# A change to a kernel

A Trainium2 kernel in raw Bass. Each change is traced through the code before it is run; then its result is given, and at the end why.

## The inputs

From the reference program:

~~~python
kernel_name = 'mk_macaron_d2_jaxref_r8_ffe9b1'
~~~

The reference program's inputs, by name, type and shape:

~~~text
L0_attn_x: float32 [4, 1024, 128]
L0_attn_W_in: float32 [128, 1056]
L0_attn_A_log: float32 [32]
L0_attn_dt_bias: float32 [32]
L0_attn_B_norm_bias: float32 [1, 64]
L0_attn_C_norm_bias: float32 [1, 64]
L0_attn_W_out: float32 [256, 128]
L0_ffn_Wg: float32 [128, 8]
L0_ffn_bg: float32 [8]
L0_ffn_W1: float32 [8, 128, 512]
L0_ffn_b1: float32 [8, 512]
L0_ffn_W2: float32 [8, 512, 128]
L0_ffn_b2: float32 [8, 128]
L1_attn_Wq: float32 [128, 128]
L1_attn_bq: float32 [128]
L1_attn_Wk: float32 [128, 128]
L1_attn_bk: float32 [128]
L1_attn_Wv: float32 [128, 128]
L1_attn_bv: float32 [128]
L1_attn_Wo: float32 [128, 128]
L1_attn_bo: float32 [128]
L1_ffn_base_w: float32 [128, 128]
L1_ffn_base_b: float32 [128]
L1_ffn_gate_w: float32 [10, 128]
L1_ffn_lora_A: float32 [8, 16, 128]
L1_ffn_lora_B: float32 [8, 128, 16]
~~~

## The kernel

This version passes the check below. Parts that the changes do not touch are left out, as marked.

~~~python
from contextlib import ExitStack
import numpy as np
import concourse.bass as bass
from concourse import mybir
ALU = mybir.AluOpType
ACT = mybir.ActivationFunctionType
F32 = mybir.dt.float32
F16 = mybir.dt.float16
I32 = mybir.dt.int32
AX_X = mybir.AxisListType.X
P = 128
D = 128
# ... lines 13 to 30 left out
class Core:
# ... lines 32 to 77 left out
    def count(self, t, counted=None):
        tile = bass.ds(t, 1)
        self.nc.vector.bn_stats(flat(self.stats[:, tile, :]), flat(self.x[:, tile, :])).then_inc(counted or self.tiles_counted, 1)
# ... lines 81 to 110 left out
def flat(ap):
    return ap.rearrange("p a b -> p (a b)")
def select_top2(nc, chain, logits, both, left, eq, key, top, order, E, left_ready):
# ... lines 114 to 125 left out
    chain.link(v.scalar_tensor_tensor(flat(logits), flat(both), -1e30, flat(logits), ALU.mult, ALU.add))
# ... lines 127 to 184 left out
        self.core, nc = core, core.nc
# ... lines 186 to 222 left out
class Preparation:
    def __init__(self, core, ctx, w):
        self.core, self.w = core, w
# ... lines 226 to 240 left out
        self.ps = ctx.enter_context(nc.psum_tensor("prep_ps", [P, 512], F32))
# ... lines 242 to 265 left out
    def act_bias(self, act):
        act.wait_ge(self.b_turned, 1)
        self.nc.scalar.copy(self.w.b1T[:], self.ps[:, 0:self.w.E * self.w.HC]).then_inc(self.b_ready, 1)
# ... lines 269 to 311 left out
    def act_halves(self, act, ps):
# ... lines 313 to 316 left out
        for i in range(2 * self.w.E + 2):
# ... lines 318 to 320 left out
            if i >= 2:
                act.wait_ge(self.low_made, i - 1)
                s.copy(self.chunk(i - 2)[3], ps[:, i % 2, :]).then_inc(self.low_ready, 1)
# ... lines 324 to 333 left out
def moe_ffn(core, tag, w, combine, after=None):
# ... lines 335 to 346 left out
    with ExitStack() as ctx:
# ... lines 348 to 354 left out
        with ExitStack() as rctx:
# ... lines 356 to 358 left out
            yT = rsb("yT", [P, 2, GROUP * P])
# ... lines 360 to 407 left out
            with nc.Block(no_gpsimd_drain=True) as block:
# ... lines 409 to 444 left out
                def _(dve):
# ... lines 446 to 483 left out
                    link(v.scalar_tensor_tensor(flat(logits[:]), flat(mine[:, 0]), -1e30, flat(logits[:]), ALU.mult, ALU.add))
# ... lines 485 to 490 left out
                    link(v.tensor_tensor_scan(flat(runs[:]), flat(go_on[:]), flat(both[:]), 0.0, ALU.mult, ALU.add))
                    v.tensor_copy(last16[:], runs[:, :, TILES - 1:TILES].rearrange("p e t -> p (e t)")).then_inc(last_ready, 1)
                    link(v.tensor_tensor(flat(both[:]), flat(runs[:]), flat(both[:]), ALU.subtract))
# ... lines 494 to 538 left out
                def _(pe):
# ... lines 540 to 546 left out
                    def score(g):
# ... lines 548 to 550 left out
                        for j in range(GROUP):
                            ins = t.matmul(ps_l[:, g % 2, j * E:(j + 1) * E], yT[:, g % 2, j * P:(j + 1) * P], w.wg[:],
# ... lines 553 to 588 left out
                def _(act):
# ... lines 590 to 597 left out
                    for g in range(GROUPS):
                        act.wait_ge(y_ready, g + 1)
                        s.copy(y16[:, g * GROUP:(g + 1) * GROUP, 0, :], y[:, g % YR]).then_inc(high_ready, 1)
# ... lines 601 to 603 left out
                        s.copy(yT[:, g % 2, :], ps_y[:, g % 2, :]).then_inc(yT_ready, 1)
# ... lines 605 to 624 left out
        with ExitStack() as ectx:
# ... lines 626 to 644 left out
            with nc.Block(no_gpsimd_drain=True) as block:
# ... lines 646 to 656 left out
                def _(pe):
# ... lines 658 to 668 left out
                    def first_layer(i):
                        pe.wait_ge(ygT_ready, i + 1)
                        e = bass.ds(owners[i], 1)
                        for c in range(HC):
# ... lines 673 to 677 left out
                            t.matmul(o, flat(high), ygT[:, i % 2, 0], start=True, stop=False)
                            t.matmul(o, flat(high), ygT[:, i % 2, 1], start=False, stop=False)
                            ins = t.matmul(o, flat(low), ygT[:, i % 2, 0], start=False, stop=True)
# ... lines 681 to 710 left out
                def _(act):
                    s.copy(ident16[:], core.ident[:]).then_inc(ident_ready, 1)
                    s.activation(core.warm[:], core.minus_half[:, 0:1], ACT.Gelu).then_inc(core.passed, 1)
                    owners = load_owners(act)
                    def copy_turned(i):
# ... lines 716 to 718 left out
                        s.copy(ygT[:, i % 2].rearrange("p n k -> p (n k)"), ps_t[:, i % 2, 0:2 * BLK]).then_inc(ygT_ready, 1)
# ... lines 720 to 787 left out
class Uses:
    GAP = 0.1
    def __init__(self, banks, full, free, streams):
# ... lines 791 to 793 left out
        read, at, moved = [0.0] * len(banks), {name: 0 for name in streams}, {name: 0.0 for name in streams}
        while at:
# ... lines 796 to 800 left out
            if when[name] < read[b]:
                moved[name] += read[b] - when[name] + 1e-5 * (1 + list(streams).index(name))
# ... lines 803 to 806 left out
            read[b] = start + done + moved[name] + self.GAP
# ... lines 808 to 824 left out
    def wait(self, eng, key):
        n, b = divmod(self.place[key], len(self.banks))
        eng.wait_ge(self.full[b], n + 1)
        return self.banks[b]
    def read(self, ins, key):
        ins.then_inc(self.free[self.place[key] % len(self.banks)], 1)
    def wait_read(self, eng, key):
        n, b = divmod(self.place[key], len(self.banks))
        eng.wait_ge(self.free[b], n + 1)
# ... lines 834 to 892 left out
def ssm(core, tag, weights, combine):
    core.next_stage()
    nc = core.nc
    NT, H, N, R, PD = BATCH_TILES, 32, 64, 2, 8
# ... lines 897 to 903 left out
    v, s_, t_, g_ = nc.vector, nc.scalar, nc.tensor, nc.gpsimd
    with ExitStack() as ctx:
# ... lines 906 to 910 left out
        yT = sb("yT", [P, NT * P])
# ... lines 912 to 943 left out
        S = {n: sem(n) for n in names}
# ... lines 945 to 970 left out
        uses = Uses([ring[:, i, :] for i in range(4)], [sem(f"full{i}") for i in range(4)], [sem(f"free{i}") for i in range(4)], streams)
# ... lines 972 to 995 left out
        with nc.Block(no_gpsimd_drain=True) as block:
            @block.tensor
            def _(pe):
                def project(g):
# ... lines 1000 to 1005 left out
                    for j in range(GROUP):
# ... lines 1007 to 1010 left out
                        uses.written(t_.matmul(ps[:, 0:RAW], yT[:, tile_columns(g % 2 * GROUP + j)], win[:, DI + XR:DP],
                                               start=True, stop=True), ("g", g, j))
                def widen(g):
                    for k, step in widths(g):
                        yield step
                        ps = uses.take(pe, ("x", g, k))
                        for i, j in enumerate([k] if k < 4 else [2 * (k - 4), 2 * (k - 4) + 1]):
                            w = win[:, 0:512] if k < 4 else win[:, 512:768]
                            ins = t_.matmul(ps if k < 4 else ps[:, i * 256:(i + 1) * 256], yT[:, tile_columns(g % 2 * GROUP + j)], w,
                                            start=True, stop=True)
                        uses.written(ins, ("x", g, k))
                def coefficients(b):
# ... lines 1023 to 1037 left out
                    t_.matmul(ps[:, 0:256], sums[:, 5, :], flat(sm["thm"][:]), start=True, stop=False, skip_group_check=True)
                    uses.written(t_.matmul(ps[:, H:256], sums[:, 7, :], flat(sm["thx"][:, 0:NT - 1]), start=False, stop=True,
# ... lines 1040 to 1043 left out
                    vn = flat(sm["vn"][:])
# ... lines 1045 to 1095 left out
                def levels(n):
# ... lines 1097 to 1123 left out
                    t_.matmul(ps_o[2][:, DI:], flat(bct[:, n % 2, 1:2, :]), state[:, n % 2, :], start=True, stop=True,
# ... lines 1125 to 1145 left out
            def _(act):
                def project(g):
# ... lines 1148 to 1153 left out
                    for j in range(GROUP):
                        n = slice(g * GROUP + j, g * GROUP + j + 1)
                        ins = s_.activation(y[:, j, :], core.x[:, g * GROUP + j, :], ACT.Identity, bias=core.tmp1[:, n], scale=core.rstd[:, n])
# ... lines 1157 to 1161 left out
                    uses.read(s_.copy(yT[:, h * GROUP * P:(h + 1) * GROUP * P], ps), ("g", g, "y"))
                    for j in range(GROUP):
# ... lines 1164 to 1167 left out
                        uses.read(s_.copy(raw[:, h * GROUP + j, :], ps[:, 0:RAW]), ("g", g, j))
# ... lines 1169 to 1173 left out
                    s_.activation(scratch[:].rearrange("p (t c) -> p t c", t=GROUP), raw[:, tiles, 0:3 * N], ACT.Square).then_inc(S["squared"], 1)
                def widen(g):
                    base = slots(g).start
                    for k, step in widths(g):
# ... lines 1178 to 1181 left out
                        if k < 4:
                            ins = s_.activation(zx[:, base + k, 0:512], ps, ACT.Silu)
                        else:
                            two = slice(base + 2 * (k - 4), base + 2 * (k - 4) + 2)
                            ins = s_.activation(zx[:, two, 512:768], ps.rearrange("p (t c) -> p t c", t=2), ACT.Silu)
                        uses.read(ins, ("x", g, k))
                def coefficients(b):
                    yield 1.6
                    act.wait_ge(S["dt_in_ready"], b + 1)
                    s_.activation(sm["e"][:], sm["u"][:], ACT.Exp).then_inc(S["dt_exp"], 1)
                    if b == 0:
                        act.wait_ge(weights.loaded, weights.LOADS)
                        s_.activation(A_b[:], A_b[:], ACT.Exp).then_inc(S["A_ready"], 1)
                    act.wait_ge(S["lam_in_ready"], b + 1)
                    s_.activation(sm["el"][:], sm["lam"][:], ACT.Exp, scale=-1.0).then_inc(S["lam_exp"], 1)
                    yield 2.4
                    act.wait_ge(S["dt_exp"], b + 1)
                    s_.activation(sm["u"][:], sm["e"][:], ACT.Ln, bias=1.0).then_inc(S["ln_done"], 1)
                    act.wait_ge(S["lam_exp"], b + 1)
                    s_.activation(sm["el"][:], sm["el"][:], ACT.Ln, bias=1.0).then_inc(S["el_done"], 1)
                    yield 5.3
                    act.wait_ge(S["ss_ready"], b + 1)
                    s_.activation(rs[:], ss[:], ACT.Ln).then_inc(S["rs_ready"], 1)
                    yield 7
                    act.wait_ge(S["el_done"], b + 1)
                    s_.activation(sm["lam"][:], sm["el"][:], ACT.Exp, scale=-1.0).then_inc(S["lam_done"], 1)
                    act.wait_ge(S["rs_ready"], 2 * b + 1)
                    s_.activation(rs[:], rs[:], ACT.Exp, scale=-0.5).then_inc(S["rs_ready"], 1)
                    act.wait_ge(S["rs_ready"], 2 * b + 2)
                    def scale_keys(h):
                        for t in range(h * GROUP, (h + 1) * GROUP):
                            for j in range(3):
                                bc = raw[:, t, j * N:(j + 1) * N]
                                ins = s_.mul(bc, bc, rs[:, t * 3 + j:t * 3 + j + 1])
                        ins.then_inc(S["bc_scaled"], 1)
                    def decays(n):
# ... lines 1218 to 1221 left out
                        if k0 == 0:
                            s_.activation(flat(sm["leafx"][:, n * GROUP:(n + 1) * GROUP]), ps[:, 0:P], ACT.Exp,
                                          scale=-1.0).then_inc(S["leafx_ready"], 1)
                        uses.read(s_.activation(outp[:, slots(g), k0:k0 + 4].rearrange("p t k h -> p k t h"),
# ... lines 1226 to 1233 left out
                    s_.activation(sm["sin"][:], sm["ang"][:], ACT.Sin).then_inc(S["sin_ready"], 1)
                    s_.activation(sm["cos"][:], sm["ang"][:], ACT.Sin, scale=0.5).then_inc(S["sin_ready"], 1)
                    act.wait_ge(S["sin_ready"], 4 * b + 2)
                    s_.activation(sm["cos"][:], sm["cos"][:], ACT.Square).then_inc(S["sin_ready"], 1)
                    act.wait_ge(S["sin_ready"], 4 * b + 3)
                    s_.activation(sm["cos"][:], sm["cos"][:], ACT.Copy, bias=1.0, scale=-2.0).then_inc(S["sin_ready"], 1)
                    yield 23
                    scale_keys(1)
                def copy_turned(n):
# ... lines 1243 to 1246 left out
                    uses.read(s_.copy(bct[:, n % 2].rearrange("p j t -> p (j t)"), ps[:, 0:2 * P]), ("t", n))
                def far_levels(n):
# ... lines 1249 to 1252 left out
                    s_.copy(far[0:96, n % 2], ps_s[0:96, n % 2, :, BLOCK:]).then_inc(S["far_ready"], 1)
                def square(n):
# ... lines 1255 to 1260 left out
                    s_.activation(usq[:], u[:, n % 2, :], ACT.Square, accum_out=uss[:, n % 2:n % 2 + 1]).then_inc(S["uss_ready"], 1)
                def turn_out(n):
# ... lines 1263 to 1266 left out
                    uses.read(s_.copy(uT[:, n % 2].rearrange("p i t -> p (i t)"), ps[:, 0:2 * P]), ("u", n))
# ... lines 1268 to 1328 left out
            def _(dve):
# ... lines 1330 to 1349 left out
                def coefficients(b):
# ... lines 1351 to 1381 left out
                    chain.link(v.tensor_scalar(flat(c["turn"]), ps[:, 0:256], 1.0 / TWO_PI, ROUND_MAGIC, ALU.mult, ALU.add))
                    chain.link(v.tensor_scalar(c["turn"], c["turn"], ROUND_MAGIC, None, ALU.subtract))
                    uses.read(v.scalar_tensor_tensor(flat(c["ang"]), flat(c["turn"]), -TWO_PI_HI, ps[:, 0:256], ALU.mult, ALU.add), ("c", b, "ang"))
# ... lines 1385 to 1389 left out
                    chain.link(v.tensor_tensor(flat(c["w"]), flat(c["g"]), ps[:, 0:256], ALU.add))
                    dve.wait_ge(S["leafx_ready"], 2 * b + 2)
                    for h in range(2):
# ... lines 1393 to 1401 left out
                        if h:
                            uses.read(ins, ("c", b, "vn"))
# ... lines 1404 to 1468 left out
                def states(n):
# ... lines 1470 to 1485 left out
                    if i:
                        uses.read(v.tensor_tensor(then, then, ps[:, 0:DI], ALU.add), ("st", n))
                    else:
                        if n:
                            dve.wait_ge(S["o_done"], 3 * n)
                        uses.read(v.tensor_copy(then, ps[:, 0:DI]), ("st", n))
# ... lines 1492 to 1511 left out
                def finish(n):
# ... lines 1513 to 1516 left out
                    uses.read(v.scalar_tensor_tensor(xt, ps[:, 0:D], urs[:, n % 2:n % 2 + 1], xt, ALU.mult, ALU.add), ("r", n))
# ... lines 1518 to 1609 left out
def layer1(core, tag, a, out, weights, combine):
# ... lines 1611 to 1619 left out
    PSLOTS = 14
    v, s_, t_, g_ = nc.vector, nc.scalar, nc.tensor, nc.gpsimd
    cut = Scores()
    NW = len(cut.works)
    with ExitStack() as ctx:
        def sb(name, shape, dt=F32):
            return ctx.enter_context(nc.sbuf_tensor(f"{tag}_{name}", shape, dt))
        def sem(name):
            return core.stage_sem(f"{tag}_{name}")
        ident16 = sb("ident16", [P, P], F16)
        wcat, lB, wqkv, wo, base_b, bias, order, tri = (weights.wcat, weights.lB, weights.wqkv, weights.wo, weights.base_b,
                                                        weights.bias, weights.order, weights.tri)
        T4 = GROUP * D
        y = [sb(f"y{i}", [P, GROUP, D]) for i in range(3)]
        yT = [sb(f"yT{i}", [P, T4]) for i in range(3)]
        z, zw, zwT = ([sb(f"{n}{i}", [P, GROUP, D]) for i in range(2)] for n in ("z", "zw", "zwT"))
        logits, left, eq, key, both = ([sb(f"{n}{i}", [P, GROUP, E]) for i in range(2)] for n in ("logits", "left", "eq", "key", "both"))
        te = [sb(f"te{i}", [P, GROUP, ET]) for i in range(2)]
        top, some = ([sb(f"{n}{i}", [P, GROUP]) for i in range(2)] for n in ("top", "some"))
        qk = sb("qk", [P, 2, GROUP, 2 * D])
        sq = sb("sq", [P, GROUP, 2 * D])
        ss, rn, rt = (sb(n, [P, GROUP * 2 * NH]) for n in ("ss", "rn", "rt"))
        split = sb("split", [P, GROUP, 2, NH, SPLIT, DK], F16)
        qkT = sb("qkT", [P, 2, HG, 2, TIME], F16)
        V = sb("V", [P, 2, BATCH_TILES, HG, HG, VW])
        vs = sb("vs", [P, 2, BATCH_TILES, HG, VP])
        probs = sb("probs", [P, PSLOTS, 2, 512])
        oTs = sb("oTs", [P, H])
        rec = sb("rec", [P, GROUP * HG])
        O = sb("O", [P, 2, GROUP, D])
        oT = sb("oT", [P, T4])
        bank = ctx.enter_context(nc.psum_tensor(f"{tag}_ps", [P, 5, 512], F32))
        bank2 = ctx.enter_context(nc.psum_tensor(f"{tag}_ps2", [P, 3, 512], F32))
        ps_s = [bank[:, 0:2, :], bank[:, 2:4, :]]
        ps_o = bank[:, 4, :]
        names = ("dve_chain pool_chain act_chain const_ready zeroed counted0 counted1 counted2 rstd0 rstd1 rstd2 y0 y1 y2 left0 left1 "
                 "exp0 exp1 zw0 zw1 base0 base1 z0 z1 x1 x2 x3 qk_taken v_taken squared ss_ready norm_ready qn_ready hi_ready split_ready "
                 "s_done e_done m_done pv_done v_staged oT_read o_done projected stored logits0 logits1 rec_ready").split()
        S = {n: sem(n) for n in names}
        def group(g):
            return slice(g * GROUP, (g + 1) * GROUP)
        BEGIN = 70
        M = [BEGIN + cut.first_work(g) for g in range(GROUPS)] + [BEGIN + NW]
        L1_AT = [0, 15] + [M[g] - (76 if g % 2 else 94) for g in range(2, GROUPS)]
        P_AT = [L1_AT[g] + 29 for g in range(GROUPS)]
        LAST_GATHER = [BEGIN + cut.last_work[s, len(cut.of(s)) - 1] + 2.6 for s in range(cut.steps)]
        E_AT = [LAST_GATHER[4 * g + 3] + 6 for g in range(GROUPS)]
        L2_AT = [E_AT[g] + 9 for g in range(GROUPS)]
        W_AT = -12
        streams = {"w": (W_AT, [(("w", 0), 0, 2), (("w", 1), 0.5, 2.5)])}
        streams |= {("o", s): (LAST_GATHER[s], [(("o", s), 3, 5)]) for s in range(cut.steps)}
        for g in range(GROUPS):
            for i, at in enumerate((L1_AT, L2_AT)):
                streams[i, g] = at[g], [((i, g, "y"), 6, 8), ((i, g, "base"), 10, 12), ((i, g, "z"), 10.8, 12.8),
                                        ((i, g, "gate"), 11.6, 13.4), ((i, g, "zw"), 21, 23), ((i, g, "moe"), 25, 27)]
            streams["p", g] = P_AT[g], [(("p", g, "y"), 6, 8), (("p", g, "qk0"), 10, 12), (("p", g, "qk1"), 10.8, 12.8), (("p", g, "v"), 11.6, 13.6)] + \
                [(("p", g, j), 32 + 1.2 * j, 34 + 1.2 * j) for j in range(GROUP)]
            streams["e", g] = E_AT[g], [(("e", g, "o"), 1, 3), (("e", g, "out"), 5, 7)]
        uses = Uses([bank2[:, i, :] for i in range(3)], [sem(f"full{i}") for i in range(3)], [sem(f"free{i}") for i in range(3)], streams)
        with nc.Block(no_gpsimd_drain=True) as block:
            @block.tensor
            def _(pe):
                def turn(key, src):
                    ps = uses.take(pe, key)
                    for j in range(GROUP):
                        ins = t_.transpose(ps[:, j * P:(j + 1) * P], src[:, j, :], core.ident[:])
                    uses.written(ins, key)
                def multiply(key, srcT, w, width):
                    ps = uses.take(pe, key)
                    for j in range(GROUP):
                        ins = t_.matmul(ps[:, j * width:(j + 1) * width], srcT[:, j * P:(j + 1) * P], w, start=True, stop=True)
                    uses.written(ins, key)
                def lora(i, g):
                    yield 6
# ... lines 1694 to 1699 stand in the diff
                    multiply((i, g, "z"), yT[2 * i], wcat[:, D:2 * D], D)
                    yield 11.6
                    multiply((i, g, "gate"), yT[2 * i], wcat[:, 2 * D:2 * D + E], E)
                    yield 21
                    pe.wait_ge(S[f"zw{i}"], g + 1)
                    turn((i, g, "zw"), zw[i])
                    yield 25
                    uses.wait_read(pe, (i, g, "zw"))
                    multiply((i, g, "moe"), flat(zwT[i][:]), lB[:], D)
                def heads(g):
                    yield 6
                    pe.wait_ge(S["y1"], g + 1)
                    turn(("p", g, "y"), y[1])
                    yield 10
                    uses.wait_read(pe, ("p", g, "y"))
                    for n in range(2):
                        ps = uses.take(pe, ("p", g, ("qk0", "qk1")[n]))
                        for j in range(2):
                            ins = t_.matmul(ps[:, j * 2 * D:(j + 1) * 2 * D], yT[1][:, (2 * n + j) * P:(2 * n + j + 1) * P], wqkv[:, 0:2 * D],
                                            start=True, stop=True)
                        uses.written(ins, ("p", g, ("qk0", "qk1")[n]))
                        yield (10.8, 11.6)[n]
                    multiply(("p", g, "v"), yT[1], wqkv[:, 2 * D:3 * D], D)
                    yield 32
                    pe.wait_ge(S["split_ready"], g + 1)
                    for j in range(GROUP):
                        yield 32 + 1.2 * j
                        ps = uses.take(pe, ("p", g, j)).bitcast(F16)
                        for n in range(2 * HG):
                            ins = t_.transpose(ps[:, n * P:(n + 1) * P],
                                               split[:, j, n // HG, n % HG * HG:n % HG * HG + HG].rearrange("p h x d -> p (h x d)"), ident16[:])
                        uses.written(ins, ("p", g, j))
                def scores():
                    for w, (s, visits) in enumerate(cut.works):
                        yield BEGIN + w - 1.1
                        g, hg, b = s // 4, s % 4, s // 8
                        if s % 4 == 0 and w == cut.first_work(g):
                            uses.wait_read(pe, ("p", g, GROUP - 1))
                            uses.wait_read(pe, ("p", g, GROUP - 2))
                        if w >= 2:
                            pe.wait_ge(S["e_done"], cut.exps_done[w - 2])
                        for part in range(2):
                            for i, (f, h) in enumerate(visits):
                                r = slice(h * 32, h * 32 + 32)
                                for kb, q0, width, at in cut.of(s)[f][part:part + 1]:
                                    ins = t_.matmul(ps_s[w % 2][:, i, at:at + width], qkT[r, b % 2, hg, 1, kb * P:(kb + 1) * P],
                                                    qkT[r, b % 2, hg, 0, q0:q0 + width], start=True, stop=True, skip_group_check=True)
                        ins.then_inc(S["s_done"], 1)
                def gathers():
                    for s in range(cut.steps):
                        NF = len(cut.of(s))
                        for f in range(NF):
                            w = cut.last_work[s, f]
                            yield max(BEGIN + w + 2.6, LAST_GATHER[s - 1] + 2.2 if s and f == 0 else 0)
                            pe.wait_ge(S["e_done"], cut.exps_done[w])
                            pe.wait_ge(S["m_done"], cut.masks_done[w])
                            if f == 0:
                                pe.wait_ge(S["v_staged"], s + 1)
                                if s:
                                    pe.wait_ge(S["oT_read"], s)
                            for kb, q0, width, at in cut.of(s)[f]:
                                for h in range(HG):
                                    n, i = cut.where[s, f, h]
                                    ins = t_.matmul(ps_o[VP * h:VP * h + VP, q0 % H:q0 % H + width], vs[:, s % 2, kb, h, :],
                                                    probs[:, n % PSLOTS, i, at:at + width],
                                                    start=(f == 0), stop=(f == NF - 1), skip_group_check=True)
                            ins.then_inc(S["pv_done"], 1)
                def turn_sums():
                    for s in range(cut.steps):
                        yield uses.at(("o", s), 3)
                        pe.wait_ge(S["oT_read"], s + 1)
                        ps = uses.take(pe, ("o", s))
                        for j in range(GROUP):
                            ins = t_.transpose(ps[:, j * P:(j + 1) * P], oTs[:, j * P:(j + 1) * P], core.ident[:])
                        uses.written(ins, ("o", s))
                def project(g):
                    yield 1
                    pe.wait_ge(S["o_done"], 4 * g + 4)
                    turn(("e", g, "o"), O[:, g % 2])
                    yield 5
                    uses.wait_read(pe, ("e", g, "o"))
                    multiply(("e", g, "out"), oT, wo[:], D)
                def turn_weights():
                    pe.wait_ge(weights.loaded, weights.LOADS)
                    for half in range(2):
                        yield 0.5 * half
                        ps = uses.take(pe, ("w", half))
                        for n, (src, k, _) in enumerate(weights.turns[4 * half:4 * half + 4]):
                            ins = t_.transpose(ps[:, n * P:n * P + k], src, core.ident[0:k, 0:k])
                        uses.written(ins, ("w", half))
                    yield 12
                    uses.wait_read(pe, ("w", 0))
                    uses.wait_read(pe, ("w", 1))
                pe.wait_ge(S["const_ready"], 1)
                interleave([(0, uses.moving("w", turn_weights())), (0, scores()), (0, gathers()), (0, turn_sums())] +
                           [(0, uses.moving(("e", g), project(g))) for g in range(GROUPS)] +
                           [(0, uses.moving(("p", g), heads(g))) for g in range(GROUPS)] +
                           [(0, uses.moving((i, g), lora(i, g))) for i in range(2) for g in range(GROUPS)])
# ... lines 1798 to 1813 stand in the diff
                        act.wait_ge(S[f"left{i}"], 2 * g)
                    uses.read(s_.copy(flat(logits[i][:]), ps[:, 0:GROUP * E]), (i, g, "gate"))
                    yield 16.8
# ... lines 1817 to 1827 stand in the diff
                        act.wait_ge(S["ss_ready"], g)
                    s_.activation(sq[:], qk[:, g % 2], ACT.Square).then_inc(S["squared"], 1)
                    yield 19
                    act.wait_ge(S["ss_ready"], g + 1)
                    if g:
                        act.wait_ge(S["qn_ready"], g)
                    s_.activation(rn[:], ss[:], ACT.Ln).then_inc(S["act_chain"], 1)
                    act.wait_ge(S["act_chain"], g + 1)
                    s_.activation(rn[:], rn[:], ACT.Exp, scale=-0.5).then_inc(S["norm_ready"], 1)
                    for j in range(GROUP):
                        yield 33.8 + 1.2 * j, ("p", g, j)
                        b, at = g // 2, (g % 2 * GROUP + j) * P
                        ps = uses.wait(act, ("p", g, j)).bitcast(F16)
                        uses.read(s_.copy(qkT[:, b % 2, :, :, at:at + P].rearrange("p g n c -> p n g c"),
                                          ps.rearrange("p (n g c) -> p n g c", n=2, g=HG)), ("p", g, j))
                def exps():
                    for w, (s, visits) in enumerate(cut.works):
                        yield BEGIN + w
                        act.wait_ge(S["s_done"], w + 1)
                        if w >= PSLOTS:
                            before, read = cut.works[w - PSLOTS]
                            act.wait_ge(S["pv_done"], cut.flushes[before, read[-1][0]])
                        for i, n, width in cut.runs[w]:
                            s_.activation(probs[:, w % PSLOTS, i:i + n, 0:width], ps_s[w % 2][:, i:i + n, 0:width], ACT.Exp,
                                          scale=SCALE / (UNIT * UNIT)).then_inc(S["e_done"], 1)
                def project(g):
                    yield 3, ("e", g, "o")
                    ps = uses.wait(act, ("e", g, "o"))
                    if g:
                        uses.wait(act, ("e", g - 1, "out"))
                    uses.read(s_.copy(oT[:], ps), ("e", g, "o"))
                def turn_weights():
                    for half in range(2):
                        yield 1.8 + 0.5 * half, ("w", half)
                        ps = uses.wait(act, ("w", half))
                        for n, (_, k, dst) in enumerate(weights.turns[4 * half:4 * half + 4]):
                            ins = s_.copy(dst, ps[:, n * P:n * P + k])
                        uses.read(ins, ("w", half))
                s_.preload_act_table_set("natural_log_exp_and_others")
                interleave([(0, uses.moving("w", turn_weights())), (0, exps())] +
                           [(0, uses.moving(("e", g), project(g))) for g in range(GROUPS)] +
                           [(0, uses.moving(("p", g), heads(g))) for g in range(GROUPS)] +
                           [(0, uses.moving((i, g), lora(i, g))) for i in range(2) for g in range(GROUPS)])
            @block.gpsimd
            def _(pool):
                chain = Chain(pool, S["pool_chain"])
                def norm(i, g):
                    yield 0
                    if i:
                        pool.wait_ge(S[f"counted{i}"], g + 1)
                    else:
                        pool.wait_ge(combine.counted, (g + 1) * GROUP)
                    ts = group(g)
                    even, odd = core.stats[:, ts, 1], core.stats[:, ts, 4]
                    half, var, mean = core.tmp1[:, ts], core.tmp2[:, ts], core.mean[:, ts]
                    g_.tensor_tensor(half, even, odd, ALU.subtract).then_inc(chain.sem, 1)
                    g_.tensor_tensor(mean, even, odd, ALU.add).then_inc(chain.sem, 1)
                    chain.n += 2
                    chain.link(g_.tensor_tensor(var, core.stats[:, ts, 2], core.stats[:, ts, 5], ALU.add))
                    chain.link(g_.tensor_tensor(half, half, half, ALU.mult))
                    g_.tensor_scalar(mean, mean, 0.5, None, ALU.mult).then_inc(chain.sem, 1)
                    g_.tensor_scalar(half, half, 0.25, None, ALU.mult).then_inc(chain.sem, 1)
                    chain.n += 2
                    pool.wait_ge(chain.sem, chain.n)
                    yield 1.5
                    chain.link(g_.tensor_scalar(var, var, 1.0 / D, LN_EPS, ALU.mult, ALU.add))
                    chain.link(g_.tensor_tensor(var, var, half, ALU.add))
                    g_.tensor_tensor(core.rstd[:, ts], var, core.minus_half[:, 0:GROUP], ALU.pow).then_inc(S[f"rstd{i}"], 1)
                def heads(g):
                    yield 23
                    pool.wait_ge(S["qn_ready"], g + 1)
                    if g:
                        uses.wait(pool, ("p", g - 1, GROUP - 1))
                        uses.wait(pool, ("p", g - 1, GROUP - 2))
                    for n in range(2):
                        qn = qk[:, g % 2].rearrange("p j (n h d) -> p j n h d", n=2, d=DK)[:, :, n]
                        for m in range(2):
                            g_.tensor_copy(split[:, :, n, :, m if n == 0 else 2 * m, :], qn).then_inc(S["hi_ready"], 1)
                            yield 23.7 + 1.4 * n + 0.7 * m
                def values():
                    for s in range(cut.steps):
                        g, hg, b = s // 4, s % 4, s // 8
                        yield M[0] - 3 if s == 0 else (LAST_GATHER[s - 2] + 2.4 if s >= 2 else M[0] - 2.5) if s % 4 else max(
                            LAST_GATHER[s - 2] + 2.4, uses.at(("p", g), 15.6))
                        if hg == 0:
                            pool.wait_ge(S["v_taken"], g + 1)
                        if s >= 2:
                            pool.wait_ge(S["pv_done"], cut.flushes[s - 2, len(cut.of(s - 2)) - 1])
                        nt = GROUP * (g % 2 + 1)
                        g_.tensor_copy(vs[:, s % 2, 0:nt, :, 0:VW], V[:, b % 2, 0:nt, hg]).then_inc(S["v_staged"], 1)
                def masks():
                    for w, (s, visits) in enumerate(cut.works):
                        yield BEGIN + w + 1.2
                        if cut.masks[w]:
                            pool.wait_ge(S["e_done"], cut.exps_done[w])
                        for i, n, at, _ in cut.masks[w]:
                            p = probs[:, w % PSLOTS, i:i + n, at:at + P]
                            g_.affine_select(p, p, [[0, n], [1, P]], ALU.is_ge, 0.0, base=0, channel_multiplier=-1).then_inc(S["m_done"], 1)
                g_.memset(vs[:], 0.0).then_inc(S["zeroed"], 1)
                pool.wait_ge(S["zeroed"], 1)
                def fetch(g):
                    for j in range(GROUP):
                        yield 4 * j if g >= 2 else j
                        tile = g * GROUP + j
                        if tile >= GRING:
                            pool.wait_ge(combine.x_added, 2 * (tile - GRING) + 2)
                        combine.fetch_row(tile, 0)
                        yield 4 * j + 2 if g >= 2 else j
                        combine.fetch_row(tile, 1)
                interleave([(0, masks()), (0, values())] + [(L1_AT[g] - (9 if g < 2 else 23), fetch(g)) for g in range(GROUPS)] + [(0, uses.moving(("p", g), heads(g))) for g in range(GROUPS)] +
                           [(at[g], norm(i, g)) for i, at in enumerate((L1_AT, P_AT, L2_AT)) for g in range(GROUPS)])
                core.clear(pool)
            @block.vector
            def _(dve):
                chain = Chain(dve, S["dve_chain"])
                shape = [P, GROUP, E]
                def normalize(i, g):
                    dve.wait_ge(S[f"rstd{i}"], g + 1)
                    for j in range(GROUP):
                        ins = core.normalize(y[i][:, j, :], g * GROUP + j)
                    ins.then_inc(S[f"y{i}"], 1)
                def count(i, g):
                    for j in range(GROUP):
                        tile = slice(g * GROUP + j, g * GROUP + j + 1)
                        ins = v.bn_stats(flat(core.stats[:, tile, :]), flat(core.x[:, tile, :]))
                    ins.then_inc(S[f"counted{i}"], 1)
                def lora(i, g):
                    lg, lf, e, k, bo, tp = logits[i][:], left[i][:], eq[i][:], key[i][:], both[i][:], top[i][:]
                    xg = core.x[:, group(g), :]
                    top_b = tp.unsqueeze(2).broadcast_to(shape)
                    def pick():
                        chain.link(v.tensor_reduce(tp, lg, AX_X, ALU.max))
                        chain.link(v.tensor_tensor(e, lg, top_b, ALU.is_equal))
                        chain.link(v.tensor_tensor(k, e, order[:].unsqueeze(1).broadcast_to(shape), ALU.mult))
                    yield 4
# ... lines 1963 to 1973 stand in the diff
                    v.tensor_tensor(lf, lg, top_b, ALU.subtract).then_inc(S[f"left{i}"], 1)
                    dve.wait_ge(S[f"left{i}"], 2 * g + 1)
                    chain.link(v.tensor_reduce(tp, k, AX_X, ALU.max))
                    chain.link(v.tensor_tensor(bo, k, top_b, ALU.is_equal))
                    yield 16
                    chain.link(v.scalar_tensor_tensor(flat(lg), flat(bo), -1e30, flat(lg), ALU.mult, ALU.add))
                    pick()
                    chain.link(v.tensor_reduce(tp, k, AX_X, ALU.max))
                    v.tensor_tensor(k, k, top_b, ALU.is_equal).then_inc(S[f"left{i}"], 1)
                    dve.wait_ge(S[f"left{i}"], 2 * g + 2)
                    yield 18.4
                    chain.link(v.tensor_tensor(bo, bo, k, ALU.add))
                    dve.wait_ge(S[f"exp{i}"], g + 1)
                    chain.link(v.tensor_tensor(te[i][:], lf[:, :, 0:ET], bo[:, :, 0:ET], ALU.mult))
                    chain.link(v.tensor_reduce(tp, te[i][:], AX_X, ALU.add))
                    chain.link(v.scalar_tensor_tensor(some[i][:], tp, 0.0, tp, ALU.is_equal, ALU.add))
                    chain.link(v.reciprocal(tp, some[i][:]))
                    chain.link(v.tensor_tensor(te[i][:], te[i][:], tp.unsqueeze(2).broadcast_to([P, GROUP, ET]), ALU.mult))
                    yield 19.2
                    uses.wait_read(dve, (i, g, "z"))
                    if g:
                        uses.wait(dve, (i, g - 1, "zw"))
                    v.tensor_tensor(zw[i][:].rearrange("p j (e r) -> p (j e) r", e=ET), z[i][:].rearrange("p j (e r) -> p (j e) r", e=ET),
                                    te[i][:].rearrange("p j e -> p (j e)").unsqueeze(2).broadcast_to([P, GROUP * ET, RANK]),
                                    ALU.mult).then_inc(S[f"zw{i}"], 1)
                    yield 22.8, (i, g, "zw")
                    ps = uses.wait(dve, (i, g, "zw"))
                    if g:
                        uses.wait(dve, (i, g - 1, "moe"))
                    uses.read(v.tensor_copy(flat(zwT[i][:]), ps), (i, g, "zw"))
                    yield 26.8, (i, g, "moe")
                    ps = uses.wait(dve, (i, g, "moe"))
                    dve.wait_ge(S[f"base{i}"], g + 1)
                    uses.read(v.tensor_tensor(xg, xg, ps.rearrange("p (j d) -> p j d", j=GROUP), ALU.add), (i, g, "moe"))
                    if i == 0:
                        uses.wait_read(dve, (i, g, "moe"))
                        count(1, g)
                def take_experts(g):
                    for j in range(GROUP):
                        yield 0.7 * j
                        combine.add(dve, g * GROUP + j)
                def heads(g):
                    b, half = g // 2, g % 2
                    yield 4
# ... lines 2018 to 2023 stand in the diff
                        if g >= 2 and n == 0:
                            dve.wait_ge(S["split_ready"], g - 1)
                        ins = v.tensor_tensor(qk[:, g % 2, 2 * n:2 * n + 2, :], ps.rearrange("p (j d) -> p j d", j=2),
                                              bias[:, 0:2 * D].unsqueeze(1).broadcast_to([P, 2, 2 * D]), ALU.add)
                        uses.read(ins, ("p", g, ("qk0", "qk1")[n]))
                    yield 13.4, ("p", g, "v")
                    uses.wait_read(dve, ("p", g, "qk0"))
                    uses.wait_read(dve, ("p", g, "qk1"))
                    dve.sem_inc(S["qk_taken"], 2)
                    ps = uses.wait(dve, ("p", g, "v"))
                    if b >= 2:
                        dve.wait_ge(S["v_staged"], 8 * (b - 1))
                    ins = v.tensor_tensor(V[:, b % 2, half * GROUP:(half + 1) * GROUP].rearrange("p t g h d -> p t (g h) d")[:, :, :, 0:DK],
                                          ps.rearrange("p (t h d) -> p t h d", t=GROUP, d=DK),
                                          bias[:, 2 * D:3 * D].rearrange("p (h d) -> p h d", d=DK).unsqueeze(1)
                                          .broadcast_to([P, GROUP, NH, DK]), ALU.add)
                    uses.read(ins, ("p", g, "v"))
                    yield 16.5
                    uses.wait_read(dve, ("p", g, "v"))
                    dve.sem_inc(S["v_taken"], 1)
                    dve.wait_ge(S["squared"], g + 1)
                    chain.link(v.tensor_reduce(ss[:], sq[:].rearrange("p j (h d) -> p (j h) d", d=DK), AX_X, ALU.add))
                    v.tensor_scalar(ss[:], ss[:], 1e-16, None, ALU.max).then_inc(S["ss_ready"], 1)
                    yield 21
                    dve.wait_ge(S["norm_ready"], g + 1)
                    chain.link(v.tensor_tensor(rt[:], rn[:], rn[:], ALU.mult))
                    chain.link(v.tensor_tensor(rt[:], rt[:], ss[:], ALU.mult))
                    chain.link(v.tensor_scalar(rt[:], rt[:], -0.5, 1.5, ALU.mult, ALU.add))
                    chain.link(v.tensor_tensor(rt[:], rt[:], rn[:], ALU.mult))
                    yield 21.6
                    qkh = qk[:, g % 2].rearrange("p j (h d) -> p (j h) d", d=DK)
                    v.scalar_tensor_tensor(qkh, qkh, UNIT, rt[:].unsqueeze(2).broadcast_to([P, GROUP * 2 * NH, DK]),
                                           ALU.mult, ALU.mult).then_inc(S["qn_ready"], 1)
                    for n in range(2):
                        qn = qk[:, g % 2].rearrange("p j (n h d) -> p j n h d", n=2, d=DK)[:, :, n]
                        for m in range(2):
                            yield 27.5 + 1.6 * n + 0.8 * m
                            hi, lo = ((m, 2 + m) if n == 0 else (2 * m, 2 * m + 1))
                            dve.wait_ge(S["hi_ready"], 4 * g + 2 * n + m + 1)
                            ins = v.tensor_tensor(split[:, :, n, :, lo, :], qn, split[:, :, n, :, hi, :], ALU.subtract)
                    ins.then_inc(S["split_ready"], 1)
                def close():
                    for s in range(cut.steps):
                        g, hg = s // 4, s % 4
                        yield LAST_GATHER[s] + 1.4
                        dve.wait_ge(S["pv_done"], cut.flushes[s, len(cut.of(s)) - 1])
                        if s:
                            uses.wait(dve, ("o", s - 1))
                        v.tensor_copy(oTs[:], ps_o).then_inc(S["oT_read"], 1)
                        yield uses.at(("o", s), 4.8)
                        o = uses.wait(dve, ("o", s)).rearrange("p (t h d) -> p t h d", t=GROUP, h=HG)
                        v.reciprocal(rec[:].rearrange("p (t h) -> p t h", h=HG).unsqueeze(3), o[:, :, :, DK:VW]).then_inc(S["rec_ready"], 1)
                        dve.wait_ge(S["rec_ready"], s + 1)
                        if hg == 0 and g >= 2:
                            uses.wait(dve, ("e", g - 2, "o"))
                        ins = v.tensor_tensor(O[:, g % 2, :, hg * 32:(hg + 1) * 32].rearrange("p t (h d) -> p t h d", d=DK), o[:, :, :, 0:DK],
                                              rec[:].rearrange("p (t h) -> p t h", h=HG).unsqueeze(3)
                                              .broadcast_to([P, GROUP, HG, DK]), ALU.mult)
                        uses.read(ins, ("o", s))
                        yield uses.at(("o", s), 5.2)
                        uses.wait_read(dve, ("o", s))
                        dve.sem_inc(S["o_done"], 1)
                def project(g):
                    xg = core.x[:, group(g), :]
                    yield 6.8, ("e", g, "out")
                    ps = uses.wait(dve, ("e", g, "out"))
                    uses.read(v.scalar_tensor_tensor(xg, ps.rearrange("p (j d) -> p j d", j=GROUP), 0.5, xg, ALU.mult, ALU.add), ("e", g, "out"))
# ... lines 2091 to 2113 left out
        core = Core(nc, ctx, a["L0_attn_x"], consts)
# ... lines 2115 to 2154 left out
~~~

## The check

Each version is built for the chip and then run in the instruction-level simulator with its race detector on. The run must end, and the outputs must be finite and agree with the reference within bounds. A version can fail by a data race, a semaphore race, a deadlock, NaN or inf, wrong values, a read of memory that it has not written, or a refusal by the build. The simulator fills memory that was never written with NaN and refuses most reads of bytes that still belong to an earlier tile.

## Change 1, to the kernel above

~~~diff
--- before.py
+++ after.py
@@ -1694,6 +1694,9 @@
                     pe.wait_ge(S[f"y{2 * i}"], g + 1)
                     turn((i, g, "y"), y[2 * i])
                     yield 10
+                    if i == 0 and g == 0:
+                        uses.wait_read(pe, ("w", 0))
+                        uses.wait_read(pe, ("w", 1))
                     uses.wait_read(pe, (i, g, "y"))
                     multiply((i, g, "base"), yT[2 * i], wcat[:, 0:D], D)
                     yield 10.8
@@ -1798,16 +1801,6 @@
             @block.scalar
             def _(act):
                 def lora(i, g):
-                    yield 8, (i, g, "y")
-                    ps = uses.wait(act, (i, g, "y"))
-                    if g:
-                        uses.wait(act, (i, g - 1, "gate"))
-                    uses.read(s_.copy(yT[2 * i][:], ps), (i, g, "y"))
-                    yield 12.6, (i, g, "z")
-                    ps = uses.wait(act, (i, g, "z"))
-                    if g:
-                        act.wait_ge(S[f"zw{i}"], g)
-                    uses.read(s_.copy(flat(z[i][:]), ps), (i, g, "z"))
                     yield 13.2, (i, g, "gate")
                     ps = uses.wait(act, (i, g, "gate"))
                     if g:
@@ -1817,11 +1810,6 @@
                     act.wait_ge(S[f"left{i}"], 2 * g + 1)
                     s_.activation(flat(left[i][:]), flat(left[i][:]), ACT.Exp).then_inc(S[f"exp{i}"], 1)
                 def heads(g):
-                    yield 8, ("p", g, "y")
-                    ps = uses.wait(act, ("p", g, "y"))
-                    if g:
-                        uses.wait(act, ("p", g - 1, "v"))
-                    uses.read(s_.copy(yT[1][:], ps), ("p", g, "y"))
                     yield 14
                     act.wait_ge(S["qk_taken"], 2 * g + 2)
                     if g:
@@ -1963,11 +1951,21 @@
                     if g:
                         uses.wait(dve, (i, g - 1, "y"))
                     normalize(2 * i, g)
+                    yield 8, (i, g, "y")
+                    ps = uses.wait(dve, (i, g, "y"))
+                    if g:
+                        uses.wait(dve, (i, g - 1, "gate"))
+                    uses.read(v.tensor_copy(yT[2 * i][:], ps), (i, g, "y"))
                     yield 12, (i, g, "base")
                     ps = uses.wait(dve, (i, g, "base"))
                     uses.read(v.scalar_tensor_tensor(xg, ps.rearrange("p (j d) -> p j d", j=GROUP), 0.5, xg, ALU.mult, ALU.add), (i, g, "base"))
                     uses.wait_read(dve, (i, g, "base"))
                     v.tensor_tensor(xg, xg, base_b[:].unsqueeze(1).broadcast_to([P, GROUP, D]), ALU.add).then_inc(S[f"base{i}"], 1)
+                    yield 12.8, (i, g, "z")
+                    ps = uses.wait(dve, (i, g, "z"))
+                    if g:
+                        dve.wait_ge(S[f"zw{i}"], g)
+                    uses.read(v.tensor_copy(flat(z[i][:]), ps), (i, g, "z"))
                     yield 15.2
                     uses.wait_read(dve, (i, g, "gate"))
                     pick()
@@ -2018,6 +2016,11 @@
                     if g:
                         uses.wait(dve, ("p", g - 1, "y"))
                     normalize(1, g)
+                    yield 8, ("p", g, "y")
+                    ps = uses.wait(dve, ("p", g, "y"))
+                    if g:
+                        uses.wait(dve, ("p", g - 1, "v"))
+                    uses.read(v.tensor_copy(yT[1][:], ps), ("p", g, "y"))
                     for n in range(2):
                         yield 11.8 + 0.8 * n, ("p", g, ("qk0", "qk1")[n])
                         ps = uses.wait(dve, ("p", g, ("qk0", "qk1")[n]))
~~~

### Trace

1. Hunks in order.
 - PE `lora`: for i=0, g=0, waits on the reads of ("w",0) and ("w",1) are added before the base matmul; semaphores free0..2.
 - ACT `lora`: the copies of PSUM to yT[2i] and z[i] go, with the waits on (i,g-1,"gate") and zw{i} >= g.
 - ACT `heads`: the copy to yT[1] goes, with the wait on (p,g-1,"v").
 - DVE `lora`: the y copy is added at 8, and the z copy at 12.8 with `dve.wait_ge(S[f"zw{i}"], g)`.
 - DVE `heads`: the copy to yT[1] is added at 8.
 - Banks are the three of `bank2`. No allocation changes.

2. PE weight waits. ACT writes the turned weights, wcat among them as far as the wait suggests. Formerly the ACT copy of yT[0] followed those copies on ACT's FIFO queue, so waiting for it covered them. Does PE still wait for them before `multiply((i, g, "base"), ...)`? The new `uses.wait_read(pe, ("w", 0))` and `("w", 1)` wait for free[b] >= n+1, incremented by the last copy of each half. `turn_weights` on PE has the same waits at -12+12 = 0, before 10. The DMA-loaded weights are covered by PE's `weights.loaded` wait before the turns. DVE adds `base_b` to `xg` after the base matmul has signalled, which follows that wait. Closed.

3. Operand legality. Each new `v.tensor_copy` has one PSUM input (512 fp32, one bank) and an SBUF fp32 output of 512 elements. The Trainium skill's PSUM page lets VectorE read PSUM and forbids only a second PSUM tensor input. `flat(z[i][:])` is [P,512] and yT is [P,T4=512]. Legal.

4. PSUM ownership. For y: PE `turn` writes the bank and increments full, DVE `uses.wait` takes full, and the copy's `uses.read` increments free. PE waits for free before the base matmul reads yT. Exactly one copy per key remains, so free counts are the same. In z, gate and base each key also has one reader. The ACT gate copy stays in its own bank. No two engines meet in one bank under these waits. Closed.

5. SBUF reuse. yT[2i] is overwritten for g after `uses.wait(dve, (i, g - 1, "gate"))`; gate is the last of the three multiplies that read yT, and PE matmuls complete in order. yT[1] is overwritten after (p,g-1,"v"), again the last reader. z[i] is written for g after zw{i} >= g, the completion of the multiply that read it. Before that multiply, `uses.wait_read(dve, (i, g, "z"))` at 19.2 waits for the copy's increment, so the same-engine read after write is guarded. `left`, `logits`, `sq` and `rn` on ACT keep their own waits on left{i}, ss_ready and qn_ready. Data order closes.

6. Program order of the new DVE waits. A wait on a DVE increment is harmless on ACT at any place, but on DVE it must stand after the instruction that increments. The increment of zw{i} number g is made at L[g-1]+19.2, and the wait is at L[g]+12.8. Is L[g]-L[g-1] always above 6.4?
 - i=0, g=1: L1_AT = 0 and 15. The wait stands at 27.8 and the increment at 19.2. Good.
 - i=0, g=3: L1_AT[3] = M[3]-76 and L1_AT[2] = M[2]-94, so the gap is M[3]-M[2]+18.

7. M[3]-M[2] is the number of works in group 2. `Scores` is left out, but its shape can be formed. `g = s // 4`, `b = s // 8`: an even group is the first 512 queries of a batch, seeing key blocks of widths 512, 384, 256, 128 (causal). `cut.of(s)[f]` holds at most two parts in a 512-wide slot: [512], [384,128], [256], which is 3 fillings. Four heads give 12 visits. `ps_s[w % 2]` has two slots, so there are 6 works per step and 24 per group. An odd group has four more full blocks: 7 fillings, 28 visits, 14 works per step, 56 per group.
 This gives M = 70, 94, 150, 174. L1_AT[2] = 56 and L1_AT[3] = 98, a gap of 42, above 6.4.

8. Positions on DVE:
 - (0,2) increment of zw0 to 3: 56+19.2 = 75.2.
 - (0,3) wait for zw0 >= 3: 98+12.8 = 110.8.
 The increment comes first in these planned positions. The old ACT copy had it at 110.6, on another queue.

9. Can the bank shifts reverse it? Uses near there, with LAST_GATHER[0] = 77.6 and [1] = 83.6 if works run in step order: (0,2) y 62, base 66, z 66.8, gate 67.6, ("o",0) 80.6, ("o",1) 86.6, (0,3) y 104. (0,3) base stands at 108, z at 108.8 and gate at 109.6. Before any shift the wait then stands at 110.8, after 75.2. The choice of bank and the exact moving rule are partly left out, so a large shift cannot be ruled out.

10. Consequence if the order were reversed. DVE reaches `dve.wait_ge(S["zw0"], 3)` with zw0 at 2. The third increment is the zw multiply of group 2, later on the same DVE queue. No other engine increments zw0. DVE stops, PE waits at (0,2) for zw0 >= 3, and everything stops. This is a hang, with no race needed.

11. y copy (0,3) at 106 waits for (0,2,"gate"), which PE writes at 67.6 and needs (0,2) y copied by DVE at 64: in order. In `heads`, P_AT[3]-P_AT[2] is also 42: the yT[1] copy of g=3 at 127+8 = 135 waits for (p,2,"v"), written at 85+11.6 = 96.6, which needs only the copy at 93. In order. For i=1 the starts follow E_AT and are many works apart (24 or 56), so the zw1 wait is far behind its increment.

12. Weighing. Memory order, operand legality and semaphore counts close. The remaining doubt is the DVE self-wait on zw0 at g=3, planned at a spacing of 42 against 6.4, with the work count reconstructed from printed shapes and the shift not worked out. The forecast is a deadlock at `dve.wait_ge(S[f"zw{i}"], g)`, by a shift that reverses the order; without such a shift the version would pass.

Verdict before the run: it deadlocks (chance of passing: 36 in 100).

### Result

The version passed the check. It also gave the right result on a Trainium2 chip.

## Why change 1 passed

A near version failed with a data race:

~~~text
RaceCondition: Single-core race (core 0)
READ(last_wcat) without proper synchronization with prior op WRITE(last_wcat) which is Activation instruction #956, but this READ is only synchronized with Activation instructions through #955.
Prior Instruction I-27116 : ACT TensorCopy wait:S[l1_full1]>=1 out=[dt.float32@last_wcat_set:[[266, 128], [1, 128]]] in=[dt.float32@l1_ps2_set+512:[[1536, 128], [1, 128]]] 
[cut]
~~~

From that version to this one:

~~~diff
--- before.py
+++ after.py
@@ -1695,4 +1695,7 @@
                     turn((i, g, "y"), y[2 * i])
                     yield 10
+                    if i == 0 and g == 0:
+                        uses.wait_read(pe, ("w", 0))
+                        uses.wait_read(pe, ("w", 1))
                     uses.wait_read(pe, (i, g, "y"))
                     multiply((i, g, "base"), yT[2 * i], wcat[:, 0:D], D)
~~~

`wcat` is written by ACT copies of the turned weights and read by PE's `multiply((i, g, "base"), yT[2 * i], wcat[:, 0:D], D)`. Before the change, PE's wait for the ACT copy into `yT[0]` also covered those writes, because that copy came later on ACT's strict FIFO. With the copy on DVE, `uses.wait_read(pe, (i, g, "y"))` says nothing about ACT. The new `uses.wait_read(pe, ("w", 0))` and `uses.wait_read(pe, ("w", 1))` restore the edge before the first base multiply.

The near version lacks exactly these lines. Its message names the write, Activation #956, which waits on `l1_full1` and reads `l1_ps2_set+512`, the second bank, so half 1. The READ's instruction is cut; it is likely that base multiply. Being synchronized only through #955 fits a bank reuse that waits for half 0 alone, also likely. The rule, from the message: a read needs an edge from the completion of the write.

The moved copies keep their ring handshakes, and `uses.wait_read(dve, (i, g, "z"))` guards the `z` read. The DVE self-wait on `zw0` could hang only if it preceded its increment; the completed run excludes that, though the printed timetable does not prove the order. The supplied result reports a correct chip run too.

The trace in hindsight. Step 7 turned "its shape can be formed" into fixed group sizes of 24 and 56 works, and step 12 rested a hang on a shift that would reverse 75.2 and 110.8. The subtraction is right, but the three-filling packing, step order and bank shift were assumed. The run shows that the `zw0` wait does not block: no shift reversed the order. The code prints `cut.first_work(g)` and `uses.moving`, not those values, but the planned positions leave 35.6 the safe way, which supported a question, not the leading forecast.

Step 2 named the right new waits but also credited `turn_weights` with waits "at -12+12 = 0, before 10". The near version had those waits and still raced, so they did not protect the read. The printed code puts them in a separate generator merged by `interleave`; only the new lines stand in the reader's own path, directly before the multiply. Step 2 should have rested on those alone and ranked this edge as the riskiest.

Step 6 says that a wait on a DVE increment is harmless on ACT at any place. That is too broad: the `zw` multiply on DVE waits for `exp{i}`, which ACT increments, so an ACT wait for that multiply placed before that `Exp` would hang both queues.

To carry over. When a copy moves from one engine to another, check which other writes of the old engine its completion used to cover, here `wcat`, and look for an explicit wait in the reader's own path. Do not forecast a same-queue hang from a guessed shift of reconstructed schedule positions.
